# A change to a kernel

A Trainium2 kernel in raw Bass. Each change is traced through the code before it is run; then its result is given, and at the end why.

## The inputs

From the reference program:

~~~python
kernel_name = 'mk_audio_tower_d1_tok_audfeat256_r4_bad35e'
~~~

The reference program's inputs, by name, type and shape:

~~~text
x: float32 [64, 4, 256]
L0_tok_W1: float32 [64, 4]
L0_tok_b1: float32 [64]
L0_tok_W2: float32 [64, 64]
L0_tok_b2: float32 [64]
L0_tok_W3: float32 [64, 4]
L0_tok_b3: float32 [64]
L0_tok_W4: float32 [64, 64]
L0_tok_b4: float32 [64]
L0_attn_Wq: float32 [64, 64]
L0_attn_bq: float32 [64]
L0_attn_Wk: float32 [64, 64]
L0_attn_bk: float32 [64]
L0_attn_Wv: float32 [64, 64]
L0_attn_bv: float32 [64]
L0_attn_Wg: float32 [64, 192]
L0_attn_bg: float32 [192]
L0_attn_input_bias: float32 [64]
L0_attn_norm_scale: float32 [64]
L0_ffn_Wr: float32 [64, 8]
L0_ffn_br: float32 [8]
L0_ffn_W1: float32 [8, 64, 64]
L0_ffn_b1: float32 [8, 64]
L0_ffn_g1: float32 [8, 64]
L0_ffn_be1: float32 [8, 64]
L0_ffn_m1: float32 [8, 64]
L0_ffn_v1: float32 [8, 64]
L0_ffn_W2: float32 [8, 64, 64]
L0_ffn_b2: float32 [8, 64]
L0_ffn_g2: float32 [8, 64]
L0_ffn_be2: float32 [8, 64]
L0_ffn_m2: float32 [8, 64]
L0_ffn_v2: float32 [8, 64]
L0_ffn_Wo: float32 [8, 64, 64]
L0_ffn_bo: float32 [8, 64]
~~~

## The kernel

This version passes the check below. Parts that the changes do not touch are left out, as marked.

~~~python
from contextlib import ExitStack
import concourse.bass as bass
from concourse import mybir
F32 = mybir.dt.float32
ALU = mybir.AluOpType
ACT = mybir.ActivationFunctionType
AX_X = mybir.AxisListType.X
P = 128
D = 64
T = 256
NB = 64
GB = 8
SB = GB // 2
G = NB // GB
PC = SB * T
HC = PC // 2
C = 128
REF = 0.45
# ... lines 19 to 34 stand in the diff
def build(nc, x, tok_W1, tok_b1, tok_W2, tok_b2, tok_W3, tok_b3, tok_W4, tok_b4, Wq, bq, Wk, bk, Wv, bv,
          Wg, bg, input_bias, norm_scale, Wr, br, W1, b1, g1, be1, m1, v1, W2, b2, g2, be2, m2, v2, Wo, bo, out):
    with ExitStack() as ctx:
        def sb(name, shape):
            return ctx.enter_context(nc.sbuf_tensor(name, shape, F32))
        def sem(name):
            return ctx.enter_context(nc.semaphore(name))
        ident = sb("ident", [P, P])
        mean_mat = sb("mean_mat", [P, P])
        center_mat = sb("center_mat", [P, P])
# ... lines 45 to 51 stand in the diff
        fw1 = sb("fw1", [P, EP, P])
# ... lines 53 to 60 left out
        col2 = sb("col2", [P, 8])
# ... lines 62 to 65 left out
        HH = sb("HH", [P, NB // 2 * T])
# ... lines 67 to 78 stand in the diff
        LF_UT = sb("LF_UT", [P, PC])
        LI = sb("LI", [P, PC])
        NN = sb("NN", [P, PC])
        K = sb("K", [P, PC])
        H2_4 = sb("H2_4", [P, PC])
# ... lines 84 to 90 stand in the diff
        ends = sb("ends", [P, GB])
        lam = sb("lam", [P, GB])
        SQL = sb("SQL", [P, PC])
        RSL = sb("RSL", [P, PC])
        zeros = sb("zeros", [P, C])
        wide_f = sb("wide_f", [P, 2])
# ... lines 97 to 111 stand in the diff
        wb = NN[:, :].rearrange("p (t c) -> p t c", t=2)
# ... lines 113 to 119 left out
        TBALL = ctx.enter_context(nc.psum_tensor("TB", [P, 2048], F32))
# ... lines 121 to 130 stand in the diff
        def hs(h):
            return slice(HC * h, HC * h + HC)
        def tc(j):
            return slice(512 * j, 512 * j + 512)
        def rowsof(ap, c=T):
            return ap.rearrange("p (n c) -> p n c", c=c)
        def hh(a, h):
            return HH[:, bass.ds(a * PC + HC * h, HC)]
        def xn2(a, h):
            return XN2[:, bass.ds(a * PC + HC * h, HC)]
        def col(name):
            i = ROWS.index(name)
            return cols[:, i:i + 1]
# ... lines 144 to 155 stand in the diff
        mask_ready = sem("mask_ready")
        mats = sem("mats")
        setup_mm = sem("setup_mm")
        setup_out = sem("setup_out")
        derived = sem("derived")
# ... lines 161 to 166 left out
        rows_out = sem("rows_out")
# ... lines 168 to 174 stand in the diff
            "o_abs", "o_exp", "o_log", "sp_out", "ee_out", "et_out",
# ... lines 176 to 184 left out
        def after(engine, semaphore, count):
            if not isinstance(count, int) or count > 0:
                engine.wait_ge(semaphore, count)
        range_min, range_mm, range_all, wide_ready = (sem(n) for n in ("range_min", "range_mm", "range_all", "wide_ready"))
        feat_cleared, hr_cleared = sem("feat_cleared"), sem("hr_cleared")
# ... lines 190 to 192 left out
        def settle(engine, it, mix, att, late):
# ... lines 194 to 200 stand in the diff
            engine.wait_ge(wide_ready, 1)
            wide = engine.value_load(wide_i[:, :], min_val=0, max_val=1)
            with engine.If(wide != 0):
# ... lines 204 to 210 left out
                if again:
# ... lines 212 to 236 stand in the diff
                    sp.dma_start(wproj[half[h], i, :], w).then_inc(att_loaded, 16)
# ... lines 238 to 240 left out
            for dst, vs in ((v_rows, (v1, v2)), (g_rows, (g1, g2))):
                for i, v in enumerate(vs):
# ... lines 243 to 257 stand in the diff
                    sp.wait_ge(b["tr_out"], 2 * g + f + 1)
# ... lines 259 to 262 left out
            for f in range(2):
                sp.wait_ge(stored[f], 64 * G)
# ... lines 265 to 277 stand in the diff
            nc.gpsimd.memset(ones_row[:, :], 1.0).then_inc(cleared, 1)
# ... lines 279 to 300 left out
            def turn(it, att, late, plain=False):
# ... lines 302 to 310 left out
                if att:
                    pool.wait_ge(s["m_out"], SB * a + SB)
# ... lines 313 to 321 stand in the diff
                    nc.gpsimd.tensor_tensor(LI[:, :], LI[:, :], NC_[:, :], ALU.add).then_inc(s["ar_out"], 1)
# ... lines 323 to 349 left out
            def clear_feat():
# ... lines 351 to 358 stand in the diff
                after(pool, b["res"], 2 * F - 3)
# ... lines 360 to 362 left out
        def _(act):
            act.wait_ge(w_cleared, 1)
            for h in range(2):
                act.dma_start(w2_raw[half[h], D * h:D * h + D], tok_W2).then_inc(mix_loaded, 16)
# ... lines 367 to 395 stand in the diff
                        act.wait_ge(ahead["l1_mm"], 2 * (done + i) + k + 1)
# ... lines 397 to 404 left out
            def turn(it, mix, att, late, plain=False):
# ... lines 406 to 408 left out
                last_late = it == G + 1 and not plain
# ... lines 410 to 424 stand in the diff
                        nc.scalar.activation(SQL[:, hs(h)], HR[:, hs(h)], ACT.Square).then_inc(s["sqo_out"], 1)
# ... lines 426 to 432 stand in the diff
                        nc.scalar.activation(RS_FS[:, hs(h)], QB[h][:, :], ACT.Ln, bias=TOK_EPS)\
                            .then_inc(s["rs_ln"], 1)
                    for h in range(2):
                        act.wait_ge(s["rs_ln"], 2 * a + h + 1)
                        nc.scalar.activation(RS_FS[:, hs(h)], RS_FS[:, hs(h)], ACT.Exp, scale=-0.5)\
# ... lines 438 to 456 stand in the diff
                        nc.scalar.activation(LI[:, hs(h)], QB[h][:, :], ACT.Tanh, bias=bias_i, scale=0.1)\
# ... lines 458 to 472 left out
                if late:
                    for h in range(2):
                        act.wait_ge(s["rr_ln"], 2 * l + h + 1)
# ... lines 476 to 482 stand in the diff
                        nc.scalar.activation(V[:, hs(h)], QB[2 + h][:, :], ACT.Identity, bias=col("bv"))\
# ... lines 484 to 488 left out
# ... lines 489 to 502 stand in the diff
                        nc.scalar.activation(SQL[:, hs(h)], QB[2 + h][:, :], ACT.Square).then_inc(s["sq2_out"], 1)
# ... lines 504 to 511 left out
                if att:
# ... lines 513 to 518 left out
                    nc.scalar.activation(SQ[:, :], SQ[:, :], ACT.Ln, bias=1.0).then_inc(s["o_log"], 1)
# ... lines 520 to 526 stand in the diff
                        nc.scalar.activation(RSL[:, hs(h)], QB[2 + h][:, :], ACT.Ln, bias=TOK_EPS)\
# ... lines 528 to 532 left out
                if last:
# ... lines 534 to 546 stand in the diff
                        nc.scalar.activation(NN[:, hs(h)], QB[2 + h][:, :], ACT.Square).then_inc(s["den_sq"], 1)
# ... lines 548 to 553 left out
                if att:
# ... lines 555 to 567 stand in the diff
# ... lines 568 to 593 left out
        def _(pe):
            pe.wait_ge(id_ready, 2)
            for _ in range(N_WARM):
                pe.matmul(QB[0][:, 0:P], ident[:, :], ident[:, :], start=True, stop=True)
# ... lines 598 to 617 stand in the diff
# ... lines 618 to 648 left out
            def values(a, n):
# ... lines 650 to 653 left out
                for c, w in ((0, T), (1, C)):
                    for k in range(2):
                        mm = pe.matmul(QB[n][half[k], T * c:T * c + w],
# ... lines 657 to 668 stand in the diff
# ... lines 669 to 689 left out
            def turn(it, mix, att, late, plain=False):
                a, l = it - 1, it - 2
                gm, ga, gl = (it - G, a - G, l - G) if plain else (it, a, l)
                last = it == G and not plain
# ... lines 694 to 715 stand in the diff
                        pe.wait_ge(s["sq_out"], 2 * a + h + 1)
                        pe.matmul(QB[h][:, :], mean_mat[:, :], SQ[:, hs(h)], start=True, stop=True)\
# ... lines 718 to 725 stand in the diff
                        pe.matmul(QB[2 + h][:, :], mean_mat[:, :], SQL[:, hs(h)], start=True, stop=True)\
                            .then_inc(s["rms_mm"], 1)
# ... lines 728 to 746 stand in the diff
                    scores(a, (0, 1))
                    scores(a, (2, 3))
# ... lines 749 to 755 stand in the diff
                            pe.wait_ge(s["at_out"], GB * a + 3 + h)
# ... lines 757 to 762 left out
# ... lines 763 to 769 stand in the diff
# ... lines 770 to 774 left out
# ... lines 775 to 781 stand in the diff
                        pe.wait_ge(s["at_out"], GB * a + 6 + h + 1)
# ... lines 783 to 795 left out
                if att and plain:
                    for h in range(2):
                        with pe.Fori(0, D) as j:
# ... lines 799 to 801 left out
# ... lines 802 to 818 stand in the diff
# ... lines 819 to 824 left out
# ... lines 825 to 831 stand in the diff
# ... lines 832 to 887 left out
        def _(dve):
            for m, v in ((mean_mat, 1.0 / D), (sum_mat, 1.0)):
                for h in range(2):
                    nc.vector.memset(m[half[h], D * h:D * h + D], v).then_inc(mats, 1)
                    nc.vector.memset(m[half[h], D * (1 - h):D * (1 - h) + D], 0.0).then_inc(mats, 1)
# ... lines 893 to 921 stand in the diff
                    nc.vector.tensor_tensor(AT[:, SB * (bb % 2) + bb // 2, :], QB[SCORE_BANK[bb]][:, 0:3 * C], causal[:, :], ALU.mult)\
                        .then_inc(s["at_out"], 1)
            def turn(it, mix, att, late, plain=False):
                a, l = it - 1, it - 2
                gm, ga, gl = (it - G, a - G, l - G) if plain else (it, a, l)
# ... lines 927 to 942 stand in the diff
# ... lines 943 to 945 left out
                if late:
                    dve.wait_ge(s["xn2_out"], 2 * l)
                    for h in range(2):
                        dve.wait_ge(s["den_out"], l + 1)
                        dve.wait_ge(s["rms_mm"], 2 * l + h + 1)
# ... lines 951 to 957 stand in the diff
# ... lines 958 to 961 left out
                        nc.vector.tensor_scalar(K[:, hs(h)], QB[2 + h][:, :], col("bk"), 1.0 / 8.0, ALU.add,
                                                ALU.mult).then_inc(s["k_out"], 1)
                    for h in range(2):
                        dve.wait_ge(s["proj_mm"], 12 * a + 6 + h + 1)
                        nc.vector.tensor_scalar(Q[:, hs(h)], QB[h][:, :], col("bq"), None, ALU.add)\
# ... lines 967 to 970 left out
                    nc.vector.scalar_tensor_tensor(out=LF_UT[:, :], in0=LF_UT[:, :], scalar=0.0, in1=SQ[:, :],
                                                   op0=ALU.min, op1=ALU.subtract).then_inc(s["lf_out"], 1)
# ... lines 973 to 982 stand in the diff
                        nc.vector.scalar_tensor_tensor(out=hh(gl, h), in0=RSL[:, hs(h)], scalar=out_scale,
# ... lines 984 to 990 stand in the diff
# ... lines 991 to 1007 left out
                if att and plain:
# ... lines 1009 to 1015 stand in the diff
                        nc.vector.tensor_copy(xn2(gl, h), QB[2 + h][:, :]).then_inc(s["xc2_out"], 1)
# ... lines 1017 to 1023 stand in the diff
                                                   op0=ALU.max, op1=ALU.add).then_inc(s["sp_out"], 1)
# ... lines 1025 to 1031 left out
                            .then_inc(s["nn_out"], 1)
# ... lines 1033 to 1039 stand in the diff
                        dve.wait_ge(s["rs2_out"], 2 * l + h + 1)
# ... lines 1041 to 1068 left out
                if att and not plain:
                    if late:
                        dve.wait_ge(s["y_out"], 2 * l + 2)
                    for n in range(SB):
                        dve.wait_ge(s["tmp_out"], SB * a + n + 1)
                        nc.vector.scalar_tensor_tensor(out=HR3[:, n, C:T], in0=SQ[:, C * n:C * n + C],
                                                       scalar=lam[:, 2 * n + 1:2 * n + 2], in1=QB[n][:, T:T + C],
# ... lines 1076 to 1085 stand in the diff
                        if not plain:
                            dve.wait_ge(s["hr_out"], SB * a + 2 * h + 2)
                            dve.wait_ge(s["hr_a"], SB * a + 2 * h + 2)
# ... lines 1089 to 1106 stand in the diff
                nc.vector.tensor_tensor(bn_t[:, i, :], bn_cols(bn), bn_cols(mn), ALU.subtract).then_inc(bn_ready, 1)
# ... lines 1108 to 1225 left out
~~~

## The check

Each version is built for the chip and then run in the instruction-level simulator with its race detector on. The run must end, and the outputs must be finite and agree with the reference within bounds. A version can fail by a data race, a semaphore race, a deadlock, NaN or inf, wrong values, a read of memory that it has not written, or a refusal by the build. The simulator fills memory that was never written with NaN and refuses most reads of bytes that still belong to an earlier tile.

## Change 1, to the kernel above

~~~diff
--- before.py
+++ after.py
@@ -19,16 +19,16 @@
 E = 8
 LN_EXP, LN, EXP_TANH = "natural_log_exp_and_others", "natural_log", "exp_and_others"
 EP = E // 2
-UW = T + 1
+UW = T + 2
+MW = T + 1
+KA, KC = 6, 7
 FC = 512
 NFC = NB // 2 * T // FC
 TOK_EPS, RMS_EPS, BN_EPS = 1e-5, 1e-8, 1e-3
-ROWS = ["tok_b1", "tok_b2", "tok_b3", "tok_b4", "bq", "bk", "bv", "bgi", "bgf", "bgo", "input_bias", "norm_scale"]
+ROWS = ["bq", "bk", "bv", "bgi", "bgf", "bgo", "input_bias", "norm_scale"]
 BN_ROWS = ["b1", "g1", "be1", "m1", "v1", "b2", "g2", "be2", "m2", "v2"]
-NM, NV, NBN = 4, len(ROWS), len(BN_ROWS) * EP
+NV, NBN = len(ROWS), len(BN_ROWS) * EP
 SCORE_BANK = (0, 1, 2, 3, 0, 1, 0, 1)
-JS = (2, 3, 0, 1)
-JS_LAST = (2, 0, 3, 1)
 WIDEST = -140.0
 N_WARM = 14
 RMS_SCALE = 2.0 ** 40
@@ -45,7 +45,7 @@
         sum_mat = sb("sum_mat", [P, P])
         causal = sb("causal", [P, 3 * C])
         cols = sb("cols", [P, NV + NBN])
-        wac = sb("wac", [4, P])
+        w_in = sb("w_in", [P, 3 * D])
         w2T = sb("w2T", [P, P])
         w4T = sb("w4T", [P, D])
         wproj = sb("wproj", [P, 6, D])
@@ -67,12 +67,11 @@
         XN2 = sb("XN2", [P, NB // 2 * T])
         feat = sb("feat", [P, T])
         decay_ends = sb("decay_ends", [P, G * GB])
-        X = sb("X", [4, GB * T])
-        A = sb("A", [P, GB * T])
-        CT = sb("CT", [P, PC])
-        Z = sb("Z", [P, GB * T])
+        X = sb("X", [P, 2, 512])
         U = sb("U", [P, GB * UW])
-        UF = sb("UF", [P, GB * UW])
+        E1 = sb("E1", [P, 2048])
+        E2 = sb("E2", [P, 2048])
+        E3 = sb("E3", [P, 1024])
         SQ = sb("SQ", [P, PC])
         XC_IS = sb("XC_IS", [P, PC])
         RS_FS = sb("RS_FS", [P, PC])
@@ -84,7 +83,7 @@
         Q = sb("Q", [P, PC])
         V = sb("V", [P, PC])
         EO = sb("EO", [P, PC])
-        M = sb("M", [P, SB * UW])
+        M = sb("M", [P, SB * MW])
         NC_ = sb("NC_", [P, PC])
         HR = sb("HR", [P, PC])
         AT = sb("AT", [P, GB, 3 * C])
@@ -97,15 +96,16 @@
         wide_i = ctx.enter_context(nc.sbuf_tensor("wide_i", [1, 1], mybir.dt.int32))
         sel = RSL[:, HC:HC + P]
         vk, m_row, mq = SQL[:, 0:HC], SQL[:, HC:PC], RSL[:, 0:HC]
-        mix_rows = SQL[0:NM, 0:P]
-        att_rows = SQL[0:NV - NM, 2 * P:3 * P]
+        att_rows = SQL[0:NV, 2 * P:3 * P]
         bn_rows = SQL[0:NBN, P:2 * P]
         w2_raw = RSL[:, 0:P]
         w4_raw = RSL[0:D, P:2 * P]
+        in_raw = SQL[0:D, 3 * P:3 * P + 2 * KC].rearrange("o (t r) -> o t r", r=KC)
+        in_rep = SQL[0:D, 4 * P:6 * P].rearrange("o (t i r) -> o t i r", t=2, r=32)
         g_rows, v_rows = XN2[:, 6 * PC:7 * PC], XN2[:, 7 * PC:8 * PC]
-        H1 = [A[:, 0:1024].rearrange("p (s c) -> p s c", s=2), A[:, 1024:2048].rearrange("p (s c) -> p s c", s=2)]
-        H2 = [Z[:, 0:1024].rearrange("p (s c) -> p s c", s=2), Z[:, 1024:2048].rearrange("p (s c) -> p s c", s=2)]
-        H2_AHEAD = [CT[:, :], Z[:, 1024:2048], U[:, 0:1024], K[:, :], H2_4[:, :], RS_FS[:, :], Z[:, 0:1024]]
+        H1 = [E1[:, 0:1024].rearrange("p (s c) -> p s c", s=2), E1[:, 1024:2048].rearrange("p (s c) -> p s c", s=2)]
+        H2 = [E2[:, 0:1024].rearrange("p (s c) -> p s c", s=2), E2[:, 1024:2048].rearrange("p (s c) -> p s c", s=2)]
+        H2_AHEAD = [E3[:, :], E2[:, 1024:2048], U[:, 0:1024], K[:, :], H2_4[:, :], RS_FS[:, :], E2[:, 0:1024]]
         H2_AHEAD = [v.rearrange("p (s c) -> p s c", s=2) for v in H2_AHEAD]
         WM = [AT[:, 0:4, 0:T], AT[:, 4:8, 0:T]]
         BOW = LF_UT[:, 0:T]
@@ -121,10 +121,7 @@
         TB = [TBALL[:, 512 * j:512 * j + 512] for j in range(4)]
         QB = [ctx.enter_context(nc.psum_tensor(f"QB{j}", [P, 512], F32)) for j in range(4)]
         U3 = U[:, :].rearrange("p (n c) -> p n c", c=UW)
-        UF3 = UF[:, :].rearrange("p (n c) -> p n c", c=UW)
-        A3 = A[:, :].rearrange("p (n c) -> p n c", c=T)
-        Z3 = Z[:, :].rearrange("p (n c) -> p n c", c=T)
-        M3 = M[:, :].rearrange("p (n c) -> p n c", c=UW)
+        M3 = M[:, :].rearrange("p (n c) -> p n c", c=MW)
         NC3 = NC_[:, :].rearrange("p (n c) -> p n c", c=C)
         HR3 = HR[:, :].rearrange("p (n c) -> p n c", c=T)
         half = [slice(0, D), slice(D, P)]
@@ -144,12 +141,16 @@
         def bn_cols(name):
             i = NV + BN_ROWS.index(name) * EP
             return cols[:, i:i + EP]
-        neg_bf, bias_i, neg_bo, a_bias, c_bias, out_scale = (col2[:, i:i + 1] for i in range(6))
+        neg_bf, bias_i, neg_bo, out_scale = (col2[:, i:i + 1] for i in range(4))
         mix_loaded = sem("mix_loaded")
         bn_loaded = sem("bn_loaded")
         att_loaded = sem("att_loaded")
         ffn_loaded = sem("ffn_loaded")
-        x_in = sem("x_in")
+        x_in = [sem("x_in0"), sem("x_in1")]
+        x_again = sem("x_again")
+        x_ones = sem("x_ones")
+        in_cleared = sem("in_cleared")
+        in_copied = sem("in_copied")
         w_cleared = sem("w_cleared")
         cleared = sem("cleared")
         id_ready = sem("id_ready")
@@ -168,7 +169,7 @@
         t2_ready = sem("t2_ready")
         folded = sem("folded")
         s = {n: sem(n) for n in (
-            "ac_mm", "a_out", "c_out", "u0_out", "mix_relu", "mix_mm", "mix_add", "uf_out", "fin_mm", "fin_add", "h1_out",
+            "mix_mm", "relu_a", "relu_v", "fin_mm", "h1_a", "h1_v",
             "lnc_mm", "sq_out", "xc_out", "var_mm", "rs_ln", "rs_out", "xn_out",
             "proj_mm", "f_out", "i_out", "k_out", "q_out", "v_out", "o_out",
             "f_abs", "f_exp", "f_log", "lf_out", "li_out", "m_out", "t1_out", "lf2_out", "lg_out",
@@ -194,7 +195,8 @@
             if mix:
                 engine.wait_ge(s["feat_out"], SB * it)
             if att:
-                engine.wait_ge(s["h1_out"], 2 * it)
+                engine.wait_ge(s["h1_a"], it)
+                engine.wait_ge(s["h1_v"], it)
             if late:
                 engine.wait_ge(s["o_h"], 2 * it - 2)
         def plain_pass(engine, turn, prepare=None, again=None):
@@ -212,25 +214,27 @@
                     for i in range(N_AHEAD + 1):
                         again(i, N_AHEAD)
         N_AHEAD = 2 * EP - 1
-        N_MIX, N_ATT, N_FFN, N_BN = NM + 5, 18, 13, len(BN_ROWS)
+        N_MIX, N_ATT, N_FFN, N_BN = 10, 18, 13, len(BN_ROWS)
         def load_rows(engine, name, v):
             i, n = ROWS.index(name), 3 if v is bg else 1
-            dst, loaded = (mix_rows[i:i + n, :], mix_loaded) if i < NM else (att_rows[i - NM:i - NM + n, :], att_loaded)
-            engine.dma_start(dst.rearrange("a (t d) -> a t d", t=2),
+            engine.dma_start(att_rows[i:i + n, :].rearrange("a (t d) -> a t d", t=2),
                              v.rearrange("(a t d) -> a t d", a=n, t=1).to_broadcast([n, 2, D]))\
-                .then_inc(loaded, 16)
+                .then_inc(att_loaded, 16)
         block = ctx.enter_context(nc.Block())
         @block.sync
         def _(sp):
-            def load_x(g):
-                return sp.dma_start(X[:, :].rearrange("d (b l) -> d b l", l=T),
-                                    x[bass.ds(g * GB, GB)].rearrange("b d l -> d b l"))
-            with nc.allow_non_contiguous_dma(reason="weights of 64 x 4"):
-                sp.dma_start(wac[:, 0:D], tok_W1.rearrange("o d -> d o")).then_inc(mix_loaded, 16)
-                sp.dma_start(wac[:, D:P], tok_W3.rearrange("o d -> d o")).then_inc(mix_loaded, 16)
-            for n, v in (("tok_b1", tok_b1), ("tok_b2", tok_b2), ("tok_b3", tok_b3), ("tok_b4", tok_b4)):
-                load_rows(sp, n, v)
-            load_x(0).then_inc(x_in, 16)
+            def load_x(g, buf, loaded):
+                for j in range(4):
+                    sp.dma_start(X[32 * j:32 * j + 4, buf, :].rearrange("d (b l) -> d b l", l=T),
+                                 x[bass.ds(g * GB + 2 * j, 2)].rearrange("b d l -> d b l")).then_inc(loaded, 16)
+            with nc.allow_non_contiguous_dma(reason="biases as columns"):
+                sp.dma_start(in_raw[:, 0, 0:4], tok_W1).then_inc(mix_loaded, 16)
+                sp.dma_start(in_raw[:, 1, 0:4], tok_W3).then_inc(mix_loaded, 16)
+                for t, r, v in ((0, 4, tok_b1), (0, 5, tok_b2), (1, 4, tok_b3), (1, 5, tok_b4), (1, 6, tok_b4)):
+                    sp.dma_start(in_raw[:, t, r:r + 1], v.rearrange("(o a) -> o a", a=1)).then_inc(mix_loaded, 16)
+            sp.wait_ge(x_ones, 1)
+            load_x(0, 0, x_in[0])
+            load_x(1, 1, x_in[1])
             sp.wait_ge(mix_loaded, 16 * N_MIX)
             for i, w in enumerate((Wg[:, D:2 * D], Wg[:, 0:D], Wk, Wq, Wv, Wg[:, 2 * D:3 * D])):
                 for h in range(2):
@@ -243,15 +247,15 @@
                     sp.dma_start(dst[:, 512 * i:512 * i + 512],
                                  v.rearrange("(a e) h -> a (e h)", a=1).to_broadcast([P, E * D]))\
                         .then_inc(rows_loaded, 16)
-            with sp.Fori(1, G) as g:
-                sp.wait_ge(s["ac_mm"], 4 * g)
-                load_x(g).then_inc(x_in, 16)
+            for g in range(2, G):
+                sp.wait_ge(s["fin_mm"], 2 * g - 2)
+                load_x(g, g % 2, x_in[g % 2])
             sp.wait_ge(wide_ready, 1)
             wide = sp.value_load(wide_i[:, :], min_val=0, max_val=1)
             with sp.If(wide != 0):
                 with sp.Fori(0, G) as g:
-                    sp.wait_ge(s["ac_mm"], 4 * (g + G))
-                    load_x(g).then_inc(x_in, 16)
+                    sp.wait_ge(s["fin_mm"], 2 * (g + G))
+                    load_x(g, 0, x_again)
             ov = out.rearrange("(g s f n) (b i) (e j) -> g s e f i n b j", g=G, s=2, f=2, n=2, i=32, e=2)
             with sp.Fori(0, G) as g:
                 for f in range(2):
@@ -265,13 +269,15 @@
         @block.gpsimd
         def _(pool):
             nc.gpsimd.memset(w2_raw[:, :], 0.0).then_inc(w_cleared, 1)
+            nc.gpsimd.memset(X[:, :, :], 1.0).then_inc(x_ones, 1)
+            nc.gpsimd.memset(in_rep, 0.0).then_inc(in_cleared, 1)
             nc.gpsimd.memset(ident[:, :], 0.0).then_inc(id_ready, 1)
             pool.wait_ge(id_ready, 1)
             nc.gpsimd.affine_select(out=ident[:, :], in_=ident[:, :], compare_op=ALU.not_equal, fill=1.0, base=0,
                                     pattern=[[-1, P]], channel_multiplier=1).then_inc(id_ready, 1)
             nc.gpsimd.memset(fw2[:, :, :], 0.0).then_inc(w_cleared, 1)
-            nc.gpsimd.memset(U3[:, :, 0:1], 0.0).then_inc(cleared, 1)
-            nc.gpsimd.memset(UF[:, :], 0.0).then_inc(cleared, 1)
+            for c in (0, UW - 1):
+                nc.gpsimd.memset(U3[:, :, c:c + 1], 0.0).then_inc(cleared, 1)
             nc.gpsimd.memset(M3[:, :, 0:1], 0.0).then_inc(cleared, 1)
             nc.gpsimd.memset(feat[:, :], 0.0).then_inc(cleared, 1)
             nc.gpsimd.memset(zeros[:, :], 0.0).then_inc(cleared, 1)
@@ -313,9 +319,9 @@
                     nc.gpsimd.tensor_tensor(rowsof(LF_UT[:, :]), rowsof(LF_UT[:, :]), M3[:, :, 0:T], ALU.add)\
                         .then_inc(s["t1_out"], 1)
                     pool.wait_ge(s["t1_out"], a + 1)
-                    nc.gpsimd.tensor_tensor(rowsof(LF_UT[:, :]), rowsof(LF_UT[:, :]), M3[:, :, 1:UW], ALU.subtract)\
+                    nc.gpsimd.tensor_tensor(rowsof(LF_UT[:, :]), rowsof(LF_UT[:, :]), M3[:, :, 1:MW], ALU.subtract)\
                         .then_inc(s["lf2_out"], 1)
-                    nc.gpsimd.tensor_tensor(rowsof(LI[:, :]), rowsof(LI[:, :]), M3[:, :, 1:UW], ALU.subtract)\
+                    nc.gpsimd.tensor_tensor(rowsof(LI[:, :]), rowsof(LI[:, :]), M3[:, :, 1:MW], ALU.subtract)\
                         .then_inc(s["lg_out"], 1)
                     pool.wait_ge(s["is_out"], a + 1)
                     pool.wait_ge(s["nd_out"], a + 1)
@@ -351,8 +357,9 @@
                 pool.wait_ge(s["feat_out"], SB * G)
                 pool.wait_ge(ahead["h2"], 2 * N_AHEAD)
                 nc.gpsimd.memset(feat[:, :], 0.0).then_inc(feat_cleared, 1)
-                nc.gpsimd.memset(U3[:, :, 0:1], 0.0).then_inc(feat_cleared, 1)
-                pool.wait_ge(feat_cleared, 2)
+                for c in (0, UW - 1):
+                    nc.gpsimd.memset(U3[:, :, c:c + 1], 0.0).then_inc(feat_cleared, 1)
+                pool.wait_ge(feat_cleared, 3)
             plain_pass(pool, plain_turn, clear_feat)
             pool.wait_ge(b["bo_out"], 1)
             for F in range(2 * G):
@@ -367,29 +374,12 @@
             act.dma_start(w4_raw.rearrange("o (t d) -> o t d", t=2),
                           tok_W4.rearrange("o (t d) -> o t d", t=1).to_broadcast([D, 2, D])).then_inc(mix_loaded, 16)
             nc.scalar.preload_act_table_set(LN_EXP)
-            act.wait_ge(derived, 2)
-            def inputs(it, js):
-                for i in js:
-                    j = JS[i]
-                    act.wait_ge(s["ac_mm"], 4 * it + i + 1)
-                    nc.scalar.activation(A3[half[0], 2 * j:2 * j + 2, :], rowsof(TB[j][half[0], :]), ACT.Identity,
-                                         bias=a_bias[half[0], :]).then_inc(s["a_out"], 1)
-                    nc.scalar.activation(A3[half[1], 2 * j:2 * j + 2, ::-1], rowsof(TB[j][half[0], :]), ACT.Identity,
-                                         bias=a_bias[half[0], :]).then_inc(s["a_out"], 1)
-            def relu(it, k, js):
-                for i in js:
-                    j = JS[i]
-                    act.wait_ge(s["mix_add"], 28 * it + 4 * k + i + 1)
-                    nc.scalar.activation(U3[:, 2 * j:2 * j + 2, 1:UW], Z3[:, 2 * j:2 * j + 2, :], ACT.Relu)\
-                        .then_inc(s["mix_relu"], 1)
-            def last_relu(it, js):
-                for i in js:
-                    j = JS_LAST[i]
-                    act.wait_ge(s["mix_add"], 28 * it + 24 + i + 1)
-                    nc.scalar.activation(UF3[half[0], 2 * j:2 * j + 2, 1:T], Z3[half[0], 2 * j:2 * j + 2, 0:T - 1],
-                                         ACT.Relu).then_inc(s["uf_out"], 1)
-                    nc.scalar.activation(UF3[half[1], 2 * j:2 * j + 2, 0:T - 1],
-                                         Z3[half[1], 2 * j:2 * j + 2, T - 2::-1], ACT.Relu).then_inc(s["uf_out"], 1)
+            act.wait_ge(cleared, 6)
+            def relu(it, k):
+                for j in (0, 2):
+                    act.wait_ge(s["mix_mm"], 32 * it + 4 * k + j + 1)
+                    nc.scalar.activation(U3[:, 2 * j:2 * j + 2, 1:T + 1], rowsof(TB[j][:, :]), ACT.Relu)\
+                        .then_inc(s["relu_a"], 1)
             def ahead_step(i, done=0):
                 if i < N_AHEAD:
                     for k in range(2):
@@ -410,15 +400,14 @@
                 if plain:
                     settle(act, it, mix, att, late)
                 if mix:
-                    inputs(it, (0, 1))
+                    after(act, s["fin_mm"], 2 * it)
+                    relu(it, 0)
                 if att:
                     for h in range(2):
                         act.wait_ge(s["lnc_mm"], 2 * a + h + 1)
                         nc.scalar.activation(SQ[:, hs(h)], QB[h][:, :], ACT.Square).then_inc(s["sq_out"], 1)
                 if last:
                     ahead_step(0)
-                if mix:
-                    inputs(it, (2, 3))
                 if late:
                     for h in range(2):
                         act.wait_ge(s["o_h"], 2 * l + h + 1)
@@ -426,7 +415,7 @@
                 if last_late:
                     ahead_step(5)
                 if mix:
-                    relu(it, 0, (0, 1))
+                    relu(it, 1)
                 if att:
                     for h in range(2):
                         act.wait_ge(s["var_mm"], 2 * a + h + 1)
@@ -438,19 +427,15 @@
                             .then_inc(s["rs_out"], 1)
                 if last:
                     ahead_step(1)
-                if mix:
-                    relu(it, 0, (2, 3))
                 if att:
                     nc.scalar.preload_act_table_set(EXP_TANH)
                 if mix:
-                    relu(it, 1, (0, 1))
+                    relu(it, 2)
                 if att:
                     for h in range(2):
                         act.wait_ge(s["proj_mm"], 12 * a + h + 1)
                         nc.scalar.activation(LF_UT[:, hs(h)], QB[2 + h][:, :], ACT.Identity, bias=neg_bf, scale=-1.0)\
                             .then_inc(s["f_out"], 1)
-                if mix:
-                    relu(it, 1, (2, 3))
                 if att:
                     for h in range(2):
                         act.wait_ge(s["proj_mm"], 12 * a + 2 + h + 1)
@@ -476,7 +461,7 @@
                         nc.scalar.activation(RSL[:, hs(h)], RSL[:, hs(h)], ACT.Exp, scale=-0.5)\
                             .then_inc(s["rr_out"], 1)
                 if mix:
-                    relu(it, 2, range(4))
+                    relu(it, 3)
                 if att:
                     for h in range(2):
                         act.wait_ge(s["proj_mm"], 12 * a + 8 + h + 1)
@@ -489,14 +474,14 @@
                 if last:
                     ahead_step(2)
                 if mix:
-                    relu(it, 3, range(4))
+                    relu(it, 4)
                 if att:
                     act.wait_ge(s["lf2_out"], a + 1)
                     nc.scalar.activation(RS_FS[:, :], LF_UT[:, :], ACT.Exp).then_inc(s["fs_out"], 1)
                     act.wait_ge(s["lg_out"], a + 1)
                     nc.scalar.activation(XC_IS[:, :], LI[:, :], ACT.Exp).then_inc(s["is_out"], 1)
                 if mix:
-                    relu(it, 4, range(4))
+                    relu(it, 5)
                 if late:
                     for h in range(2):
                         act.wait_ge(s["l2c_mm"], 2 * l + h + 1)
@@ -520,7 +505,7 @@
                 if last:
                     ahead_step(3)
                 if mix:
-                    relu(it, 5, range(4))
+                    relu(it, 6)
                 if late:
                     for h in range(2):
                         act.wait_ge(s["var2_mm"], 2 * l + h + 1)
@@ -534,13 +519,11 @@
                     act.wait_ge(s["ik_out"], G)
                     ahead_step(4)
                 if mix:
-                    last_relu(it, (0, 1))
+                    relu(it, 7)
                 if att and not plain:
                     for h in range(2):
                         act.wait_ge(s["ut_mm"], 2 * a + h + 1)
                         nc.scalar.activation(LF_UT[:, hs(h)], QB[h][:, :], ACT.Identity).then_inc(s["ut_out"], 1)
-                if mix:
-                    last_relu(it, (2, 3))
                 if att:
                     for h in range(2):
                         act.wait_ge(s["den_mm"], 2 * a + h + 1)
@@ -555,13 +538,12 @@
                     act.wait_ge(s["ee_out"], a + 1)
                     nc.scalar.activation(EO[:, :], EO[:, :], ACT.Exp, scale=-1.0).then_inc(s["et_out"], 1)
                 if mix:
-                    for h in range(2):
-                        act.wait_ge(s["fin_add"], 2 * it + h + 1)
-                        nc.scalar.activation(hh(gm, h), Z[:, hs(h)], ACT.Relu, bias=c_bias).then_inc(s["h1_out"], 1)
+                    act.wait_ge(s["fin_mm"], 2 * it + 1)
+                    nc.scalar.activation(hh(gm, 0), TB[0][:, :], ACT.Relu).then_inc(s["h1_a"], 1)
             turn(0, True, False, False)
-            act.wait_ge(derived, 6)
+            act.wait_ge(derived, 4)
             turn(1, True, True, False)
-            act.wait_ge(setup_out, 5)
+            act.wait_ge(setup_out, 7)
             for i, n in enumerate(("v1", "v2")):
                 nc.scalar.activation(bn_s[:, i, :], bn_cols(n), ACT.Ln, bias=BN_EPS).then_inc(bn_ln, 1)
             act.wait_ge(bn_ln, 2)
@@ -598,20 +580,31 @@
             pe.wait_ge(mix_loaded, 16 * N_MIX)
             pe.transpose(TB[0][:, 0:P], w2_raw, ident[:, :]).then_inc(setup_mm, 1)
             pe.transpose(TB[1][:, 0:D], w4_raw, ident[0:D, 0:D]).then_inc(setup_mm, 1)
-            pe.transpose(TB[2][:, 0:NM], mix_rows, ident[0:NM, 0:NM]).then_inc(setup_mm, 1)
-            pe.wait_ge(setup_out, 3)
+            pe.wait_ge(in_copied, 2)
+            for t in range(2):
+                pe.transpose(TB[2][:, D * t:D * t + D], in_rep[:, t].rearrange("o i r -> o (i r)"),
+                             ident[0:D, 0:D]).then_inc(setup_mm, 1)
+            pe.wait_ge(setup_out, 5)
             pe.wait_ge(cleared, 6)
-            def inputs(it, js):
-                for j in js:
-                    pe.matmul(TB[j][:, :], wac[:, :], X[:, tc(j)], start=True, stop=True).then_inc(s["ac_mm"], 1)
-            def layer(it, k, js):
-                for j in js:
+            def inputs(it, k, buf):
+                for j in range(4):
+                    if k > 0:
+                        pe.wait_ge(s["relu_v" if j % 2 else "relu_a"], 16 * it + 2 * (k - 1) + j // 2 + 1)
+                    elif j < 2:
+                        after(pe, s["h1_v" if j else "h1_a"], it)
+                    mm = pe.matmul(TB[j][:, :], w_in[32 * j:32 * j + KA, 0:P], X[32 * j:32 * j + KA, buf, :],
+                                   start=True, stop=(k == 0))
                     if k == 0:
-                        pe.wait_ge(s["u0_out"], 4 * it + JS.index(j) + 1)
-                    else:
-                        pe.wait_ge(s["mix_relu"], 24 * it + 4 * (k - 1) + JS.index(j) + 1)
-                    pe.matmul(TB[j][:, :], w2T[:, :], U3[:, 2 * j:2 * j + 2, 0:T], start=True, stop=True)\
-                        .then_inc(s["mix_mm"], 1)
+                        mm.then_inc(s["mix_mm"], 1)
+            def layer(it, k, buf):
+                inputs(it, k, buf)
+                for j0 in (0, 2):
+                    for j in (j0, j0 + 1):
+                        for r in range(2):
+                            down = r ^ (j % 2 * (k - 1) % 2)
+                            mm = pe.matmul(TB[j][half[r ^ (j % 2)], :], w2T[half[r], D * r:D * r + D],
+                                           U3[half[r], 2 * j:2 * j + 2, 2 * down:2 * down + T], start=False, stop=True)
+                        mm.then_inc(s["mix_mm"], 1)
             def project(a, l, p, late):
                 freed = (None, "rs_ln", "f_out", "i_out", "k_out", "q_out")[p]
                 for h in range(2):
@@ -657,12 +650,22 @@
                                        LF_UT[:, C * (2 * n + c) + D * k:C * (2 * n + c) + D * k + D],
                                        AT[:, SB * k + n, T * c:T * c + w], start=True, stop=True)
                 mm.then_inc(s["av_mm"], 1)
-            def final(it, h):
-                pe.wait_ge(s["uf_out"], 8 * it + 4 * h + 4)
-                for k in range(2):
-                    n = SB * k + 2 * h
-                    mm = pe.matmul(TB[h][half[k], :], w4T[:, :], UF3[:, n:n + 2, 0:T], start=True, stop=True)
-                mm.then_inc(s["fin_mm"], 1)
+            def final(it, buf):
+                def half_sum(a, start):
+                    for j in (0, 2, 3, 1):
+                        down = a ^ (j // 2)
+                        r = down ^ (j % 2)
+                        if start:
+                            pe.wait_ge(s["relu_v" if j % 2 else "relu_a"], 16 * it + 14 + j // 2 + 1)
+                        mm = pe.matmul(TB[j % 2][half[j // 2], :], w4T[half[r], :],
+                                       U3[half[r], 2 * j:2 * j + 2, 2 * down:2 * down + T], start=start, stop=not start)
+                        if not start and j in (2, 1):
+                            mm.then_inc(s["fin_mm"], 1)
+                half_sum(0, True)
+                for j in range(4):
+                    pe.matmul(TB[j % 2][half[j // 2], :], w_in[32 * j:32 * j + KC, P:P + D], X[32 * j:32 * j + KC, buf, :],
+                              start=False, stop=False)
+                half_sum(1, False)
             def experts_in(t, banks, done):
                 F = t // EP
                 for i in range(2):
@@ -694,22 +697,23 @@
                 last_late = it == G + 1 and not plain
                 if plain:
                     settle(pe, it, mix, att, late)
-                if mix:
-                    pe.wait_ge(x_in, 16 * it + 16)
-                    after(pe, s["mix_add"], 28 * it)
-                    inputs(it, JS[0:2])
+                buf = 0 if plain else it % 2
+                if mix:
+                    if plain:
+                        pe.wait_ge(x_again, 64 * gm + 64)
+                    else:
+                        pe.wait_ge(x_in[buf], 64 * (it // 2) + 64)
+                    inputs(it, 0, buf)
                 if att:
                     for h in range(2):
                         if not plain:
                             after(pe, s["hr_out"], SB * a - SB + h + 1)
-                        pe.wait_ge(s["h1_out"], 2 * a + h + 1)
+                        pe.wait_ge(s["h1_v" if h else "h1_a"], a + 1)
                         center(QB[h], h, hh(ga, h), s["lnc_mm"])
                 if last:
                     ahead_step(0)
                 if mix:
-                    after(pe, s["fin_add"], 2 * it)
-                    inputs(it, JS[2:4])
-                    layer(it, 0, JS[0:2])
+                    layer(it, 1, buf)
                 if att:
                     for h in range(2):
                         pe.wait_ge(s["xc_out"], 2 * a + h + 1)
@@ -718,8 +722,6 @@
                             .then_inc(s["var_mm"], 1)
                 if last_late:
                     ahead_step(5)
-                if mix:
-                    layer(it, 0, JS[2:4])
                 if late:
                     for h in range(2):
                         pe.wait_ge(s["sqo_out"], 2 * l + h + 1)
@@ -728,19 +730,19 @@
                 if last:
                     ahead_step(1)
                 if mix:
-                    layer(it, 1, JS)
+                    layer(it, 2, buf)
                 if att:
                     for p in range(4):
                         project(a, l, p, late)
                 if mix:
-                    layer(it, 2, JS)
+                    layer(it, 3, buf)
                 if att:
                     for p in range(4, 6):
                         project(a, l, p, late)
                 if last:
                     ahead_step(2)
                 if mix:
-                    layer(it, 3, JS)
+                    layer(it, 4, buf)
                 if att and not plain:
                     pe.wait_ge(s["k_out"], 2 * a + 2)
                     pe.wait_ge(s["q_out"], 2 * a + 2)
@@ -749,7 +751,7 @@
                 if last_late:
                     ahead_step(6)
                 if mix:
-                    layer(it, 4, JS)
+                    layer(it, 5, buf)
                 if late:
                     for h in range(2):
                         if att:
@@ -763,7 +765,7 @@
                 if last:
                     ahead_step(3)
                 if mix:
-                    layer(it, 5, JS)
+                    layer(it, 6, buf)
                 if att and not plain:
                     scores(a, (6, 7))
                 if late:
@@ -775,7 +777,7 @@
                 if last:
                     ahead_step(4)
                 if mix:
-                    layer(it, 6, JS_LAST)
+                    layer(it, 7, buf)
                 if att and not plain:
                     for h in range(2):
                         pe.wait_ge(s["u_out"], 2 * a + h + 1)
@@ -802,17 +804,17 @@
                             pe.wait_ge(rec, J * REC + 2)
                             pe.matmul(QB[0][:, :], sel, K[:, hs(h)], start=True, stop=True)
                             pe.matmul(QB[1][:, :], sel, Q[:, hs(h)], start=True, stop=True).then_inc(bcast_mm, 1)
-                for n in range(SB):
-                    if att and not plain:
+                if mix:
+                    final(it, buf)
+                if att and not plain:
+                    for n in range(SB):
                         values(a, n)
-                    if mix and n % 2 == 1:
-                        final(it, n // 2)
             turn(0, True, False, False)
             pe.wait_ge(att_loaded, 16 * N_ATT)
-            pe.transpose(QB[2][:, 0:NV - NM], att_rows, ident[0:NV - NM, 0:NV - NM]).then_inc(setup_mm, 1)
+            pe.transpose(QB[2][:, 0:NV], att_rows, ident[0:NV, 0:NV]).then_inc(setup_mm, 1)
             pe.wait_ge(bn_loaded, 16 * N_BN)
             pe.transpose(QB[3][:, 0:NBN], bn_rows, ident[0:NBN, 0:NBN]).then_inc(setup_mm, 1)
-            pe.wait_ge(setup_out, 5)
+            pe.wait_ge(setup_out, 7)
             pe.wait_ge(mats, 9)
             turn(1, True, True, False)
             turn(2, True, True, True)
@@ -825,7 +827,7 @@
             pe.transpose(QB[0][0:1, 0:P], wide_f[:, 0:1], ident[:, :]).then_inc(range_mm, 1)
             ahead_step(7)
             def wait_cleared():
-                pe.wait_ge(feat_cleared, 2)
+                pe.wait_ge(feat_cleared, 3)
             plain_pass(pe, turn, wait_cleared, ahead_step)
             pe.wait_ge(s["feat_out"], SB * G)
             pe.wait_ge(bn_ready, 8)
@@ -893,29 +895,23 @@
             dve.wait_ge(mats, 8)
             dve.wait_ge(id_ready, 2)
             nc.vector.tensor_tensor(center_mat[:, :], ident[:, :], mean_mat[:, :], ALU.subtract).then_inc(mats, 1)
-            for i, (dst, src) in enumerate(((w2T[:, :], TB[0][:, 0:P]), (w4T[:, :], TB[1][:, 0:D]),
-                                            (cols[:, 0:NM], TB[2][:, 0:NM]))):
-                dve.wait_ge(setup_mm, i + 1)
+            dve.wait_ge(mix_loaded, 16 * N_MIX)
+            dve.wait_ge(in_cleared, 1)
+            for t, n in enumerate((KA, KC)):
+                nc.vector.tensor_copy(in_rep[:, t, :, 0:n], in_raw[:, t:t + 1, 0:n].to_broadcast([D, 4, n]))\
+                    .then_inc(in_copied, 1)
+            for i, (dst, src, n) in enumerate(((w2T[:, :], TB[0][:, 0:P], 1), (w4T[:, :], TB[1][:, 0:D], 2),
+                                               (w_in[:, 0:D], TB[2][:, 0:D], 4), (w_in[:, D:P], TB[2][:, 0:D], 4),
+                                               (w_in[:, P:P + D], TB[2][:, D:P], 4))):
+                dve.wait_ge(setup_mm, n)
                 nc.vector.tensor_copy(dst, src).then_inc(setup_out, 1)
-            dve.wait_ge(setup_out, 3)
-            nc.vector.tensor_tensor(a_bias, col("tok_b1"), col("tok_b2"), ALU.add).then_inc(derived, 1)
-            nc.vector.scalar_tensor_tensor(out=c_bias, in0=col("tok_b4"), scalar=2.0, in1=col("tok_b3"),
-                                           op0=ALU.mult, op1=ALU.add).then_inc(derived, 1)
             dve.wait_ge(cleared, 6)
             dve.wait_ge(mask_ready, 3)
-            def add(it, k, js):
-                for i, j in enumerate(js):
-                    dve.wait_ge(s["mix_mm"], 28 * it + 4 * k + i + 1)
-                    nc.vector.tensor_tensor(Z[:, tc(j)], TB[j][:, :], A[:, tc(j)], ALU.add).then_inc(s["mix_add"], 1)
-            def start(it, js):
-                for i in js:
-                    j = JS[i]
-                    dve.wait_ge(s["ac_mm"], 4 * it + i + 1)
-                    nc.vector.tensor_copy(CT[half[j // 2], 512 * (j % 2):512 * (j % 2) + 512], TB[j][half[1], :])\
-                        .then_inc(s["c_out"], 1)
-                    dve.wait_ge(s["a_out"], 8 * it + 2 * i + 2)
-                    nc.vector.tensor_scalar(U3[:, 2 * j:2 * j + 2, 1:UW], A3[:, 2 * j:2 * j + 2, :], 0.0, None,
-                                            ALU.max).then_inc(s["u0_out"], 1)
+            def relu(it, k):
+                for j in (1, 3):
+                    dve.wait_ge(s["mix_mm"], 32 * it + 4 * k + j + 1)
+                    nc.vector.tensor_scalar(U3[:, 2 * j:2 * j + 2, 1:T + 1], rowsof(TB[j][:, :]), 0.0, None, ALU.max)\
+                        .then_inc(s["relu_v"], 1)
             def scores(a, bs):
                 for bb in bs:
                     dve.wait_ge(s["at_mm"], GB * a + bb + 1)
@@ -927,16 +923,15 @@
                 if plain:
                     settle(dve, it, mix, att, late)
                 if mix:
-                    dve.wait_ge(s["fin_add"], 2 * it)
-                    start(it, (0, 1))
+                    after(dve, s["fin_mm"], 2 * it)
+                    relu(it, 0)
                 if att:
                     dve.wait_ge(s["nn_out"], SB * a)
                     for h in range(2):
                         dve.wait_ge(s["sq_out"], 2 * a + h + 1)
                         nc.vector.tensor_copy(XC_IS[:, hs(h)], QB[h][:, :]).then_inc(s["xc_out"], 1)
                 if mix:
-                    start(it, (2, 3))
-                    add(it, 0, JS)
+                    relu(it, 1)
                 if att:
                     for h in range(2):
                         dve.wait_ge(s["xc_out"], 2 * a + h + 1)
@@ -951,7 +946,7 @@
                         nc.vector.tensor_tensor(RSL[:, hs(h)], QB[2 + h][:, :], NN[:, hs(h)], ALU.add)\
                             .then_inc(s["rms_add"], 1)
                 if mix:
-                    add(it, 1, JS)
+                    relu(it, 2)
                 if att:
                     if late:
                         dve.wait_ge(s["ik_out"], a)
@@ -973,10 +968,10 @@
                     dve.wait_ge(s["lf_out"], a + 1)
                     dve.wait_ge(s["li_out"], a + 1)
                     for n in range(SB):
-                        nc.vector.tensor_tensor_scan(M3[:, n, 1:UW], LF_UT[:, T * n:T * n + T], LI[:, T * n:T * n + T],
+                        nc.vector.tensor_tensor_scan(M3[:, n, 1:MW], LF_UT[:, T * n:T * n + T], LI[:, T * n:T * n + T],
                                                      0.0, ALU.add, ALU.max).then_inc(s["m_out"], 1)
                 if mix:
-                    add(it, 2, JS)
+                    relu(it, 3)
                 if late:
                     for h in range(2):
                         dve.wait_ge(s["y_out"], 2 * l + h + 1)
@@ -984,7 +979,7 @@
                                                        in1=hh(gl, h), op0=ALU.mult, op1=ALU.add)\
                             .then_inc(s["h2_out"], 1)
                 if mix:
-                    add(it, 3, JS)
+                    relu(it, 4)
                 if att and not plain:
                     scores(a, range(0, 4))
                     dve.wait_ge(s["lf2_out"], a + 1)
@@ -1009,7 +1004,7 @@
                     nc.vector.memset(NC_[:, :], 0.0).then_inc(s["nd_out"], 1)
                     nc.vector.memset(HR[:, :], 0.0).then_inc(hr_cleared, 1)
                 if mix:
-                    add(it, 4, JS)
+                    relu(it, 5)
                 if late:
                     for h in range(2):
                         dve.wait_ge(s["sq2_out"], 2 * l + h + 1)
@@ -1017,7 +1012,7 @@
                 if att and not plain:
                     scores(a, range(4, 6))
                 if mix:
-                    add(it, 5, JS)
+                    relu(it, 6)
                 if att:
                     dve.wait_ge(s["o_log"], a + 1)
                     nc.vector.scalar_tensor_tensor(out=EO[:, :], in0=EO[:, :], scalar=0.0, in1=SQ[:, :],
@@ -1033,7 +1028,7 @@
                 if att and not plain:
                     scores(a, range(6, 8))
                 if mix:
-                    add(it, 6, JS_LAST)
+                    relu(it, 7)
                 if late:
                     for h in range(2):
                         dve.wait_ge(s["xc2_out"], 2 * l + h + 1)
@@ -1076,10 +1071,8 @@
                                                        op0=ALU.mult, op1=ALU.add).then_inc(s["hr_a"], 1)
                         nc.vector.tensor_copy(HR3[:, n, 0:C], QB[n][:, 0:C]).then_inc(s["hr_out"], 1)
                 if mix:
-                    for h in range(2):
-                        dve.wait_ge(s["fin_mm"], 2 * it + h + 1)
-                        nc.vector.tensor_tensor(Z[:, hs(h)], TB[h][:, :], CT[:, hs(h)], ALU.add)\
-                            .then_inc(s["fin_add"], 1)
+                    dve.wait_ge(s["fin_mm"], 2 * it + 2)
+                    nc.vector.tensor_scalar(hh(gm, 1), TB[1][:, :], 0.0, None, ALU.max).then_inc(s["h1_v"], 1)
                 if att:
                     dve.wait_ge(s["et_out"], a + 1)
                     for h in range(2):
@@ -1089,18 +1082,18 @@
                         nc.vector.tensor_tensor(HR[:, hs(h)], HR[:, hs(h)], EO[:, hs(h)], ALU.mult)\
                             .then_inc(s["o_h"], 1)
             turn(0, True, False, False)
-            dve.wait_ge(setup_mm, 4)
-            nc.vector.tensor_copy(cols[:, NM:NV], QB[2][:, 0:NV - NM]).then_inc(setup_out, 1)
             dve.wait_ge(setup_mm, 5)
+            nc.vector.tensor_copy(cols[:, 0:NV], QB[2][:, 0:NV]).then_inc(setup_out, 1)
+            dve.wait_ge(setup_mm, 6)
             nc.vector.tensor_copy(cols[:, NV:NV + NBN], QB[3][:, 0:NBN]).then_inc(setup_out, 1)
-            dve.wait_ge(setup_out, 4)
+            dve.wait_ge(setup_out, 6)
             nc.vector.tensor_scalar(neg_bf, col("bgf"), -1.0, None, ALU.mult).then_inc(derived, 1)
             nc.vector.tensor_scalar(bias_i, col("bgi"), col("input_bias"), 0.1, ALU.add, ALU.mult).then_inc(derived, 1)
             nc.vector.tensor_scalar(neg_bo, col("bgo"), -1.0, None, ALU.mult).then_inc(derived, 1)
             nc.vector.tensor_scalar(out_scale, col("norm_scale"), RMS_SCALE ** 0.5, None, ALU.mult)\
                 .then_inc(derived, 1)
             turn(1, True, True, False)
-            dve.wait_ge(setup_out, 5)
+            dve.wait_ge(setup_out, 7)
             dve.wait_ge(bn_rs, 1)
             for i, (gn, bn, mn) in enumerate((("g1", "b1", "m1"), ("g2", "b2", "m2"))):
                 nc.vector.tensor_tensor(bn_s[:, i, :], bn_s[:, i, :], bn_cols(gn), ALU.mult).then_inc(bn_ready, 1)
~~~

### Trace

1. Hunks in order.
- Constants: `UW = T + 2`, `MW = T + 1`, `KA, KC = 6, 7`. `ROWS` loses four names, `NM` and `JS` go.
- Buffers: `wac` becomes `w_in`; `X` becomes [P,2,512]; A, CT, Z, UF go; E1, E2, E3 come; M uses MW.
- Views: `in_raw`, `in_rep` in SQL; H1, H2, H2_AHEAD move to E1..E3.
- Semaphores: x_in pair, x_again, x_ones, in_cleared, in_copied, relu_a, relu_v, h1_a, h1_v.
- SP: bias columns, four-part `load_x`, double buffer.
- Pool: ones in X, zeros in in_rep, two pad columns of U, feat_cleared to 3.
- ACT: even banks' relu from PSUM, h1_a. DVE: odd banks, h1_v.
- PE: inputs accumulated in PSUM before each layer, half-array matmuls, new `final`, moved before `values`.
- Setup counts of setup_mm, setup_out and derived shift.

2. Space and semaphores. Removed: wac 512 B, A 8192, CT 4096, Z 8192, UF 8224, and half of X. Added: 768 + 20480 B, and U grows 32 B. SBUF shrinks. Nine names leave `s`, four enter, five others are new, so the net is zero.

3. Setup loads. mix_loaded: W1, W3, five bias columns, two w2 halves and w4 make 10, equal to `N_MIX`. in_raw is SQL columns 384..397, in_rep 512..767, att_rows 256..383 on 8 rows, bn_rows 128..255. None overlap. The first full writer of SQL is the `sqo_out` Square in a late turn, after setup has been read.

4. Does in_rep reach w_in with every row right? DVE waits mix_loaded and `in_cleared`, then copies 6 and 7 columns into four blocks of 32. PE waits `in_copied` 2 and transposes [64,128] to [128,64] in TB[2] columns 0:64 and 64:128. DVE waits setup_mm 4 for all three w_in copies, and PE waits `setup_out` 5. Rows 32j+0..3 are W, 4 is b1, 5 is b2; for t=1 they are b3, b4, b4. This equals the old a_bias and b3+2·b4. Later setup_mm is 5 and 6, setup_out 6 and 7, derived 4; the printed waits match.

5. X. `memset(X, 1.0)` precedes the DMA through `wait_ge(x_ones, 1)`; DMA covers rows 32j..32j+3, leaving rows 4..6 one. The loads for buffer 0 are g=0,2,4,6. Load g=2 waits fin_mm ≥ 2 and g=3 waits ≥ 4, so turn g-2 has finished with the buffer. PE waits `64 * (it // 2) + 64`: turn 0 at 64, turn 2 at 128, turn 7 at 256 on x_in[1]. Load g+2 is issued only after the previous wait was met, so increments do not mix. In the plain pass load g waits fin_mm ≥ 2(g+8) and PE waits x_again 64·gm+64. That is ordered as well.

6. A possible build fault: `x_in[buf]` needs `it` as a Python integer in ordinary turns. Turns 0, 1, 2 are literal; the loop for the middle turns on PE is left out. `plain` avoids the lookup. This stays open on an unseen line.

7. Counts per turn. mix_mm: k=0 gives 4 and layers 1..7 give 28, total 32. Bank j at layer k waits 32it+4k+j+1, matching issue order 0,1,2,3. relu_a and relu_v give 2 × 8 = 16. PE at k waits 16it+2(k-1)+j//2+1, that bank's own relu of k-1, so the PSUM read and U write are finished before the bank is overwritten. relu(k) overwrites U after mix_mm of the same bank, so the U reads are done.

8. Is the direction tracking right? Even j keeps direction r in half r. Odd j writes half r^1. At k=1 both halves hold the same relu(a), and down=r. At k=2, `j % 2 * (k - 1) % 2` is 1, so half 0 uses down=1, matching its contents. At k=7 the term is 0; afterwards half r holds direction r^1. `final` takes `r = down ^ (j % 2)`, correct for both parities. Slice start 0 reads t-1 and start 2 reads t+1, with zero pads at columns 0 and 257. `w2T[half[r], D*r:D*r+D]` is the diagonal block.

9. `final` output. j maps to bank j%2, half j//2, the old n = SB·k+2h layout. Order 0,2,3,1: j=0 waits relu_a 15, j=2 waits 16, j=3 waits relu_v 16 (hence also bank 1 read), j=1 waits 15. The start flags fall on separate quadrants; the input and second sums accumulate there. The first fin_mm comes after j=2 completes TB[0], the second after j=1 completes TB[1]. ACT reads TB[0] at 2it+1 and DVE reads TB[1] at 2it+2, in different banks.

10. PSUM collision on PE. The input matmul at row tile 32j and the half-array matmuls write the same bank and quadrants from different row tiles. The Trainium skill's PSUM page says such writes can collide on silicon when they overlap, with software left to synchronise them. In a layer, inputs of j+1..3 lie between the two for j=0; for j=3, six layer matmuls lie between. In `final` about four matmuls separate writes of one region. PE completes matmuls in program order, so values are ordered; whether the check models row-tile overlap stays a risk.

11. Next turn. inputs k=0 wait h1_a and h1_v ≥ it for banks 0 and 1; banks 2 and 3 were read before `final` ended. relu(0) waits fin_mm ≥ 2it before rewriting U. At turn G, center waits h1_a and h1_v ≥ G before `ahead_step(0)`, so the banks are free. H2_AHEAD's use of U follows PE's `final` through PE order.

12. Deadlock. PE layer k stands where old layer k-1 stood, and relu(k) where relu or add k-1 stood. relu(2) on ACT now wholly precedes f_out; it needs layer 2, which PE issues before project. relu(1) on ACT needs layer 1, issued before var_mm. `final` precedes `values`: it needs relu(7), which ACT issues before ut_out and DVE before the hr loop, neither needing values. No cycle appears.

13. Clears. cleared: two U pads, M, feat, zeros, ones_row = 6, matching the waits. feat_cleared: 3, waited by Pool and PE. U pads overwritten by the ahead buffer are cleared before the plain pass. M slices printed use MW; scan width is 1..256.

14. Operands. K=6 or 7 at bases 0/32/64/96, K=64 at 0/64, output columns 0 or 64, N=512 in one bank: legal. Relu writes SBUF from one PSUM input.

15. Weighing: no printed line yields a certain fault. The riskiest new access is the accumulating write into TB[j] after another bank user, closed by the per-bank `relu_a`/`relu_v` waits in `inputs`. What remains is the unseen loop form and row-tile overlap. The forecast is a pass.

Verdict before the run: it passes the check (chance of passing: 77 in 100).

### Result

The version failed with a data race.

~~~text
PsumBankConflict: PSUM bank conflict (core 0): PE WRITE(TB) and the earlier PE WRITE(TB) both use PSUM bank 0, partitions 0-31, and nothing orders them: the earlier instruction is PE instruction #107 and engine PE is only synchronized with PE instructions through #106. PSUM collision: two Tensor Engine matmuls from different row tiles (stationary operands at SBUF partitions 0 and 64, tiling mode 64x64) write the same PSUM bank quadrant (partitions 0-63 and 0-63) without ordering. The PE array runs different row tiles of one tiling mode concurrently; on trn2 this is NRT error 1004 (PSUM_COLLISION) at 4 or more fp32 columns per matmul and silently wrong sums at 1-2 columns.
Prior Instruction I-3513 :  PE Matmult wait:S[relu_a]>=15 out=[dt.float32@TB_set:[[2048, 64], [1, 512]]] in=[dt.float32@U_set:[[2064, 64], [258, 2], [1, 256]], dt.float32@w4T_set:[[64, 64], [1, 64]]] start_tensor_calc=True stop_tensor_calc=False tile_size=(64, 64) tile_position=(0, 0) 
Current Instruction I-3524 :  PE Matmult out=[dt.float32@TB_set:[[2048, 64], [1, 512]]] in=[dt.float32@U_set+132098:[[2064, 64], [258, 2], [1, 256]], dt.float32@w4T_set+4096:[[64, 64], [1, 64]]] start_tensor_calc=False stop_tensor_calc=True tile_size=(64, 64) tile_position=(64, 0) 
~~~

## Trying a fix

Step 10 found this fault in `final`. I-3513 is `half_sum(0, True)`, j=0, r=0, row tile 0; I-3524 is `half_sum(1, False)`, j=0, r=1, row tile 64. Both write `TB[0]`, `half[0]`. Program order does not separate row tiles of one tiling mode that write the same bank quadrant; a completion wait or an explicit drain does.

~~~diff
--- before.py
+++ after.py
@@ -378,5 +378,5 @@
             def relu(it, k):
                 for j in (0, 2):
-                    act.wait_ge(s["mix_mm"], 32 * it + 4 * k + j + 1)
+                    act.wait_ge(s["mix_mm"], 33 * it + 4 * k + j + 1)
                     nc.scalar.activation(U3[:, 2 * j:2 * j + 2, 1:T + 1], rowsof(TB[j][:, :]), ACT.Relu)\
                         .then_inc(s["relu_a"], 1)
@@ -664,6 +664,8 @@
                 half_sum(0, True)
                 for j in range(4):
-                    pe.matmul(TB[j % 2][half[j // 2], :], w_in[32 * j:32 * j + KC, P:P + D], X[32 * j:32 * j + KC, buf, :],
-                              start=False, stop=False)
+                    mm = pe.matmul(TB[j % 2][half[j // 2], :], w_in[32 * j:32 * j + KC, P:P + D],
+                                   X[32 * j:32 * j + KC, buf, :], start=False, stop=False)
+                mm.then_inc(s["mix_mm"], 1)
+                pe.wait_ge(s["mix_mm"], 33 * it + 33)
                 half_sum(1, False)
             def experts_in(t, banks, done):
@@ -910,5 +912,5 @@
             def relu(it, k):
                 for j in (1, 3):
-                    dve.wait_ge(s["mix_mm"], 32 * it + 4 * k + j + 1)
+                    dve.wait_ge(s["mix_mm"], 33 * it + 4 * k + j + 1)
                     nc.vector.tensor_scalar(U3[:, 2 * j:2 * j + 2, 1:T + 1], rowsof(TB[j][:, :]), 0.0, None, ALU.max)\
                         .then_inc(s["relu_v"], 1)
~~~

The last input matmul of `final` raises `mix_mm` to 33·it+33, and PE waits for it, so all four first sums have completed before any second sum. Both `relu` bases move from 32 to 33 per turn. Layers keep one row tile per bank half. No semaphore is added, and the wait needs only earlier PE work, so it cannot deadlock. An unseen `mix_mm` user or a race further on that this one hid remains the risk. Chance of passing: 77 in 100.

The patched version failed with a data race.

~~~text
RaceCondition: Single-core race (core 0)
WRITE(SQ) without proper synchronization with prior op READ(SQ) which is DVE instruction #575, but this WRITE is only synchronized with DVE instructions through #574.
Prior Instruction I-9872 : DVE TensorScalarPtr wait:S[tmp_out]>=26 out=[dt.float32@HR_set+384:[[1024, 128], [1, 128]]] in=[dt.float32@SQ_set+128:[[1024, 128], [1, 128]], dt.float32@lam_set+3:[[8, 128], [1, 1]], dt.float32@QB1_set+256:[[512, 128], [1, 128]]] op0=AluOpType.mult reverse0=False op1=AluOpType.add reverse1=False apply_transpose=False is_tensor_scalar_addr=False is_scalar_tensor_tensor=True is_tensor_tensor_scan=False negate_second_output=False  update:S[hr_a]++1
[cut]
~~~

### A second try, on top of the first

The first cure held: the PSUM fault is gone and one it hid shows. I-9872's `tmp_out` >= 26 means a=6, n=1: DVE #575 reads `SQ` in turn 7. The message is cut before the writer; the printed match is the `sq_out` Square, h=0, in turn 8. It waits `lnc_mm`, whose center waits `hr_out` >= 25, the n=0 copy, hence #574, and `h1_a`. The old `h1_out` followed DVE's `fin_add`, issued after the `hr` loop; `h1_a` follows only `fin_mm`. Mix turns regain that order when `inputs` waits `h1_v`, but turn 8 has no mix. The first center must therefore wait `h1_v` >= a+1, which follows every n on DVE. Placing it on PE covers `SQ` and the banks, and works in the plain pass, where `hr_a` is not raised.

~~~diff
--- before.py
+++ after.py
@@ -711,5 +711,6 @@
                         if not plain:
                             after(pe, s["hr_out"], SB * a - SB + h + 1)
-                        pe.wait_ge(s["h1_v" if h else "h1_a"], a + 1)
+                        pe.wait_ge(s["h1_a"], a + 1)
+                        pe.wait_ge(s["h1_v"], a + 1)
                         center(QB[h], h, hh(ga, h), s["lnc_mm"])
                 if last:
~~~

Turn 8's first center now follows `h1_v` >= 8, so the Square of `SQ` follows all four DVE reads of turn 7. That `h1_v` needs only the earlier `final` and `hr` loop, so no cycle arises; mix turns already wait it in `inputs`. No count changes. The remaining risk is another ordering that `h1_out` or `fin_add` once carried into turns 8 and 9, or into left-out Pool lines. Chance of passing: 80 in 100.

The patched version passed the check.

The run confirms that both reported races are gone; it was not made on a chip. Both waits cure: they follow the last first sum and DVE's `hr` loop. The first also waits for four input matmuls; the second makes h=0's centering wait for bank 1's relu. "The first center must therefore wait" is too strong: ACT's Square could wait for `hr_a`. "Layers keep one row tile per bank half" holds for 64x64 matmuls only. "Step 10 found this fault in `final`" says too much: step 10 named the hazard but not this pair of sums. The second message is cut before its writer, and the call that makes turn 8 is left out, so the pairing with turn 8's Square is inferred. The passing run agrees with it.

## Why change 1 failed

The Trainium skill's PSUM page leaves it to software to order writes from different row tiles. The old `final` used the full `w4T[:, :]`, a single row tile, with one start/stop matmul per output. That page measured error 1004 at 4 or more columns when such writes overlap.

For `SQ`, a rewrite must follow the other engine's last read; a wait on the first of four ordered reads covers one.

The trace in hindsight. Step 10 went wrong. It cited the row-tile hazard, then leaned on "PE completes matmuls in program order, so values are ordered". Completion order does not stop two row tiles writing together. Spacing is not a wait.

It also never set the two sums side by side. `r = down ^ (j % 2)` flips between them for every j, so all four bank halves have the pair. Its "about four" is loose: adjacent writers of one region have 1 to 5 matmuls between them, and the two sums have 7. Within a layer, the 64x64 pair writes different halves. Step 15's "no printed line yields a certain fault" is therefore false: both sums and the lack of a wait between them are printed.

Step 11 noted the `h1_a` and `h1_v` waits at turn G only for freeing banks. Step 12 checked the changed order only for cycles. Neither asked which DVE reads the removed `h1_out` had kept ahead of ACT's Square. The run after the first try showed that race, and the patched version closes it.

To carry over. When full-array matmuls are split into ones that use part of the array's rows, list row tile, bank and quadrant for every write, accumulating or not. Where two row tiles of one tiling mode meet in the same bank and quadrant, require a completion wait or an explicit drain, not program order. When a semaphore is split or moved to another engine, list what the old one ordered, also in turns that skip a branch.
